# Macaron transformer layer: two expert mixtures around multi-head attention

A Trainium2 kernel in raw Bass, and a series of changes to it. Each change is traced through the code, then its result is given.

The kernel keeps the activations `x` in SBUF and runs two laps of a capacity-limited mixture of 64 experts with a shared expert, with attention over 64 batch-and-head units between them. The tensor engine transposes chunks, routes tokens, and forms projections, scores and expert products in PSUM; the scalar and vector engines take the results out, often as a high and a low half for a three-product matmul. The pool engine does small SBUF arithmetic and the gathers and scatters of expert rows, and the sync engine issues most loads and stores. Each engine runs its own instruction stream, and counting semaphores such as `lo_done`, `x_added` and `v_sum` order the streams and guard the double buffers and shared PSUM banks. On the vector engine a `Chain` semaphore also orders dependent instructions of the same queue.

## The inputs

The reference program's inputs, by name, type and shape:

~~~text
L0_attn_x: float32 [4, 512, 256]
L0_attn_wq_codes: float32 [256, 2048]
L0_attn_wq_scales: float32 [8, 2048]
L0_attn_bq: float32 [2048]
L0_attn_wk_codes: float32 [256, 2048]
L0_attn_wk_scales: float32 [8, 2048]
L0_attn_bk: float32 [2048]
L0_attn_wv_codes: float32 [256, 2048]
L0_attn_wv_scales: float32 [8, 2048]
L0_attn_bv: float32 [2048]
L0_attn_wo_codes: float32 [2048, 256]
L0_attn_wo_scales: float32 [64, 256]
L0_attn_bo: float32 [256]
L0_ffn_router_w: float32 [64, 256]
L0_ffn_router_bias: float32 [64]
L0_ffn_gate_w: float32 [64, 64, 256]
L0_ffn_up_w: float32 [64, 64, 256]
L0_ffn_down_w: float32 [64, 256, 64]
L0_ffn_sh_gate_w: float32 [2, 256, 256]
L0_ffn_sh_up_w: float32 [2, 256, 256]
L0_ffn_sh_down_w: float32 [2, 256, 256]
~~~

## The kernel

This version passes the check below. Parts that the changes do not touch are left out, as marked.

~~~python
from contextlib import ExitStack
import numpy as np
import concourse.bass as bass
from concourse import mybir
F32 = mybir.dt.float32
F32R = mybir.dt.float32r
I32 = mybir.dt.int32
BF16 = mybir.dt.bfloat16
ACT = mybir.ActivationFunctionType
ALU = mybir.AluOpType
X = mybir.AxisListType.X
P = 128
D = 256
DC = D // P
N = 2048
NT = N // P
E = 64
K = 4
F = 64
CAP = 32
SH = 512
SM = SH // P
EPS = 1e-5
CH = 512
NCH = N // CH
EG = 4
NG = E // EG
ROW = D + E
H = 16
B = 4
S = 512
HD = 128
BLK = 32
U = H * B
PAIRS = H // 2
SCALE = 1.0 / float(np.sqrt(np.float32(HD)))
RAWS, XGS, YS, ZS = 5, 4, 3, 4
ZPIECES = 4
RANK = 16384.0
LOW, LOWER = -3.0e38, -3.2e38
def f32(ap):
    return ap.bitcast(F32)
class Chain:
    def __init__(self, eng, sem):
        self.eng, self.sem, self.n = eng, sem, 0
    def did(self, ins):
        self.n += 1
        ins.then_inc(self.sem, 1)
    def wait(self):
        self.eng.wait_ge(self.sem, self.n)
class Place:
    def __init__(self, nc, ctx):
        self.nc, self.ctx = nc, ctx
    def keep(self, name, shape, dt=F32):
        return self.ctx.enter_context(self.nc.sbuf_tensor(name, shape, dt))
    def start_map(self, size):
        slab = self.ctx.enter_context(self.nc.sbuf_tensor("map", [P, size // 4], F32))
        self.base = self.nc.sbuf_base - size
        self.end = size
        return slab
    def at(self, offset, name, shape, dt=F32):
        size = int(np.prod(shape[1:])) * (2 if dt == BF16 else 4)
        assert offset + size <= self.end, (name, offset, size, self.end)
        return self.nc.alloc_sbuf_tensor_at(name, shape, dt, offset=self.base + offset)
    def banks(self, names):
        with ExitStack() as ctx:
            return [ctx.enter_context(self.nc.psum_tensor(n, [P, 512], F32)) for n in names]
def pair_of(u):
    return u // (2 * B)
def batch_of(u):
    return (u % (2 * B)) // 2
def head_of(u):
    return 2 * pair_of(u) + u % 2
def mm3(pe, out, lhs, rhs, first, last):
    pe.matmul(out, lhs[0], rhs[0], start=first, stop=False)
    pe.matmul(out, lhs[0], rhs[1], start=False, stop=False)
    return pe.matmul(out, lhs[1], rhs[0], start=False, stop=last)
def macaron_layer(nc, a, out):
    rows = nc.dram_tensor("rows", (N, ROW), F32).ap()
    zrows = [nc.dram_tensor(f"zrows{n}", (K * N + NG * P, D), F32).ap() for n in range(2)]
    with ExitStack() as ctx:
# ... lines 82 to 171 left out
        ctx.enter_context(nc.psum_tensor("all_banks", [P, 8 * 512], F32))
# ... lines 173 to 178 left out
        sems = [nc.alloc_semaphore(name=n) for n in names.split()]
        q = dict(zip(names.split(), sems))
        def several(name, count):
            group = [nc.alloc_semaphore(name=f"{name}{s}") for s in range(count)]
            sems.extend(group)
            return group
# ... lines 185 to 187 left out
        def _():
            nc.clear_and_free_semaphores(sems)
            nc.all_engine_barrier()
        block = ctx.enter_context(nc.Block())
        CONSTS, JOBS, LOW_JOBS = 13, 8, 7
# ... lines 193 to 205 left out
        def job_bank(j):
            return prep_bank[j % 4][:, 0:DC * E] if j == 0 else prep_bank[j % 4][:]
        def xn_of(C):
            return axn if 4 <= C < 8 else xn[C % 4]
        def turn_bank(C):
            return tb if C < 4 else b_p
        def chunk_of(C):
            return C if C < 4 else C - 4
        def early(lap):
            return (10, 8)[lap]
        def raw_gu(s, k, which, h):
            return raw[s][:, which * 2 * D + h * D + k * P:which * 2 * D + h * D + (k + 1) * P]
        def raw_down(s, h, k):
            base = 4 * D + k * D + 2 * h * F
            return raw[s][:, base:base + 2 * F]
        @block.tensor
        def _(pe):
# ... lines 223 to 231 left out
            def turn(C):
# ... lines 233 to 246 left out
                for h in range(2):
                    if 0 < C < 4:
                        pe.wait_ge(q["lo_done"], 2 * (C - 1) + h + 1)
                    for t in range(2):
                        for d in range(DC):
# ... lines 252 to 254 left out
            def router(C):
                c = chunk_of(C)
                pe.wait_ge(q["lo_done"], 2 * C + 2)
                if C == 0:
                    pe.wait_ge(q["p_lo"], 1)
# ... lines 260 to 267 left out
            def gate_up(n):
# ... lines 269 to 276 left out
                if n % 16 == early(lap):
                    pe.wait_ge(q["sb_gu0"], NG * (lap + 1))
                    pe.wait_ge(q["sb_gu1"], NG * (lap + 1))
                    pe.wait_ge(q["sb_d"], NG * (lap + 1))
                    pe.wait_ge(q["ehid_done"], NG * (lap + 1))
                if n >= 2:
                    pe.wait_ge(q["hid_ready"], n - 1)
# ... lines 284 to 288 left out
            def down(c):
                lap = c // NCH
                pe.wait_ge(q["hlo_done"], SM * (c + 1))
                if c == 0:
                    pe.wait_ge(q["lo_done"], 2 * NCH)
                elif c == NCH:
                    pe.wait_ge(q["o_lo"], U)
                    pe.wait_ge(q["ax_added"], 2 * U)
                else:
                    pe.wait_ge(q["x_added"], 2 * c)
                if c % NCH >= 2:
                    pe.wait_ge(q["sb_x"], NG * (lap + 1))
# ... lines 301 to 308 left out
            def turn_mask(lap):
                pe.wait_ge(q["mask_ready"], NCH * (lap + 1))
                pe.wait_ge(q["sh_done"], NCH * (lap + 1))
                for i in range(NT // 2):
                    ins = pe.transpose(rl[i // 4][:, (i % 4) * P:(i % 4 + 1) * P],
# ... lines 314 to 316 left out
            def rank(lap):
                pe.wait_ge(q["consts"], CONSTS)
                for b in range(2):
                    pe.wait_ge(q["maskT_sb"], 2 * lap + b + 1)
                    pe.matmul(rl[b][:], rank_w[:], maskT[:, b * 512:(b + 1) * 512], start=True, stop=True
                              ).then_inc(q["kidx_done"], 1)
            def candidates(lap):
                pe.wait_ge(q["first_done"], lap + 1)
                for b in range(2):
                    ins = pe.matmul(rl0[0:E, b * CAP:(b + 1) * CAP], ident[:, b * E:(b + 1) * E], first[:],
                                    start=True, stop=True)
                ins.then_inc(q["cand_done"], 1)
            def table(lap):
                pe.wait_ge(q["top_done"], lap + 1)
                for j in range(EG):
                    ins = pe.matmul(rl1[j * CAP:(j + 1) * CAP, 0:NG], top[:], selj[:, j, :], start=True, stop=True)
                ins.then_inc(q["tab_done"], 1)
            def turn_expert(G):
                lap, g, r = G // NG, G % NG, G % RAWS
                if g == 0:
                    pe.wait_ge(q["hid_ready"], 16 * lap + early(lap))
                    pe.wait_ge(q["x_added"], 2 * (NCH * lap + early(lap) // SM))
                    pe.wait_ge(q["idx_ready"], lap + 1)
                pe.wait_ge(raw_in[r], 64 * (G // RAWS + 1))
                pe.wait_ge(q["sb_gu0"], G)
                pe.wait_ge(q["sb_gu1"], G)
                for k in range(DC):
# ... lines 344 to 347 left out
                    ins.then_inc(q["turned"], 1)
                pe.wait_ge(q["sb_d"], G)
                for h in range(2):
                    for k in range(DC):
# ... lines 352 to 358 left out
            def expert_in(G):
# ... lines 360 to 362 left out
                pe.wait_ge(q["sb_x"], G + 1)
                pe.wait_ge(q["ehid_done"], G)
                for k in range(DC):
                    for e in range(EG):
                        gu = guT[s][:, k, :].rearrange("p (w e f) -> p w e f", w=2, e=EG)[:, :, e, :]
                        ins = pe.matmul(b_act[e * CAP:(e + 1) * CAP, 0:2 * F], xgT[s][:, k, e * CAP:(e + 1) * CAP], gu,
                                        start=(k == 0), stop=(k == DC - 1))
                ins.then_inc(q["act_done"], 1)
            def expert_hidden(G):
                pe.wait_ge(q["ehid_done"], G + 1)
                pe.wait_ge(q["sb_h"], G)
                pe.transpose(b_h[:, 0:P], ehid[G % 2][:].rearrange("p h f -> p (h f)"), ident[:]).then_inc(q["h_turned"], 1)
            def expert_out(G):
                s = G % 2
                pe.wait_ge(q["sb_h"], G + 1)
                pe.wait_ge(q["sb_d"], G + 1)
                pe.wait_ge(q["y_sb"], G)
                for h in range(2):
                    ins = pe.matmul(b_y[h * 2 * CAP:(h + 1) * 2 * CAP, 0:D], ehT[s][:, h * 2 * CAP:(h + 1) * 2 * CAP],
                                    dT[s][:, h, :], start=True, stop=True)
                ins.then_inc(q["y_done"], 1)
            def experts(lap):
                turn_expert(NG * lap)
                for g in range(NG):
                    G = NG * lap + g
                    expert_in(G)
                    if g + 1 < NG:
                        turn_expert(G + 1)
                    if g > 0:
                        expert_out(G - 1)
                    expert_hidden(G)
                expert_out(NG * lap + NG - 1)
            def project(bank, n, u):
                b0, h = batch_of(u) * S, u % 2
                for d in range(DC):
                    ins = mm3(pe, bank[:], [t[:, 2 * n + d, h * HD:(h + 1) * HD] for t in w[pair_of(u) % 2]],
                              [t[:, d, b0:b0 + S] for t in xT], d == 0, d == DC - 1)
                return ins
            def queries(u):
                if u % (2 * B) == 0:
                    pe.wait_ge(q["aw_ready"], 2 * pair_of(u) + 2)
                if u < 2 * B:
                    pe.wait_ge(q["lo_done"], 2 * (4 + max(batch_of(u), u % 2)) + 2)
                if u > 0:
                    pe.wait_ge(q["v_sum"], u)
                project(b_p0, 0, u).then_inc(q["q_done"], 1)
            def keys_of(u):
                if u > 0:
                    pe.wait_ge(q["k_lo"], u)
                project(b_p1, 1, u).then_inc(q["k_done"], 1)
            def values(n):
                pe.wait_ge(q["q_lo"], n + 1)
                for t in range(2):
                    t0 = batch_of(n) * S + (2 * (n % 2) + t) * P
                    for d in range(DC):
                        ins = mm3(pe, b_p0[:, t * D:(t + 1) * D], [u[:, d, t0:t0 + P] for u in xT],
                                  [u[:, 4 + d, :] for u in w[pair_of(n) % 2]], d == 0, d == DC - 1)
                ins.then_inc(q["v_done"], 1)
            def scores(u, i):
                if u == 0 and i < 2:
                    pe.wait_ge(q["hid_ready"], 15 + i)
# ... lines 424 to 438 left out
            def probs_values(u, kb):
# ... lines 440 to 442 left out
                if kb == 0:
                    if u > 0:
                        pe.wait_ge(q["o_lo"], u)
                    else:
                        pe.wait_ge(q["x_added"], 2 * NCH)
                h = u % 2
                ins = mm3(pe, b_o[:], [t[:, kb, h * HD:(h + 1) * HD] for t in v[(u // 2) % 2]], [t[:] for t in prT[kb % 2]],
# ... lines 450 to 573 left out
        def _(act):
# ... lines 575 to 581 left out
            def zero_out(piece):
                n = K * N // ZPIECES
                act.wait_ge(q["chain"], 1)
                act.dma_start(zrows[0][piece * n:(piece + 1) * n, :].rearrange("(p a r) d -> p a (r d)", p=P, r=4),
                              zero[:].unsqueeze(1).broadcast_to([P, n // P // 4, 4 * D])).then_inc(zeroed[0], 16)
            def normalise(C):
                act.wait_ge(q["nmr_ready"], C + 1)
# ... lines 589 to 604 left out
            def silu(n):
                act.wait_ge(q["gu_done"], n + 1)
                if n >= 2:
                    act.wait_ge(q["hid_ready"], n - 1)
                act.activation(sil[n % 2][:], gate[n % 2][:], ACT.Silu).then_inc(q["sil_done"], 1)
            def hidden_high(n):
                act.wait_ge(q["hid_ready"], n + 1)
                if n % SM == 0 and n > 0:
                    act.wait_ge(q["down_done"], 2 * (n // SM))
                act.activation(hT[0][:, n % SM, :], hid[n % 2][:], ACT.Copy).then_inc(q["hhi_done"], 1)
            def exp_weights(lap):
                act.wait_ge(q["sh_done"], NCH * (lap + 1))
                act.activation(ex[:], ex[:], ACT.Exp).then_inc(q["exp_done_w"], 1)
            def mask_out(lap):
                for b in range(2):
                    act.wait_ge(q["maskT_done"], 2 * lap + b + 1)
                    act.activation(maskT[:, b * 512:(b + 1) * 512], rl[b][:], ACT.Copy).then_inc(q["maskT_sb"], 1)
            def turned(G):
                s = G % 2
                act.wait_ge(q["turned"], 4 * G + 1)
                if G >= 2:
                    act.wait_ge(q["act_done"], G - 1)
                act.activation(guT[s][:, 0, :], b_gu[0][:], ACT.Copy).then_inc(q["sb_gu0"], 1)
# ... lines 628 to 633 left out
            def expert_silu(G):
                act.wait_ge(q["act_done"], G + 1)
                if G >= 2:
                    act.wait_ge(q["ehid_done"], G - 1)
                act.activation(esil[G % 2][:], b_act[:, 0:F], ACT.Silu).then_inc(q["esil_done"], 1)
            def expert_hidden(G):
                act.wait_ge(q["h_turned"], G + 1)
                if G >= 2:
                    act.wait_ge(q["y_done"], G - 1)
                act.activation(ehT[G % 2][:], b_h[:, 0:P], ACT.Copy).then_inc(q["sb_h"], 1)
# ... lines 644 to 649 left out
            def experts(lap):
                turned(NG * lap)
                gathered(NG * lap)
                for g in range(NG):
                    G = NG * lap + g
                    if g + 1 < NG:
                        turned(G + 1)
                    expert_silu(G)
                    if g + 1 < NG:
                        gathered(G + 1)
                    if g > 0:
                        expert_out(G - 1)
                    expert_hidden(G)
                expert_out(NG * lap + NG - 1)
            def queries(u):
                act.wait_ge(q["q_done"], u + 1)
                if u >= 2:
                    act.wait_ge(q["s_done"], 4 * (u - 1))
                h = head_of(u)
                act.activation(qT[u % 2][0][:], b_p0[:], ACT.Identity, bias=bq[:, h:h + 1]).then_inc(q["q_hi"], 1)
# ... lines 670 to 689 left out
            def turned_probs(u, kb):
                act.wait_ge(q["t_done"], 4 * u + kb + 1)
                if 4 * u + kb >= 2:
                    act.wait_ge(q["pv_done"], 4 * u + kb - 1)
                act.activation(prT[kb % 2][0][:], b_t[kb % 2][:], ACT.Copy).then_inc(q["pt_hi"], 1)
            def outputs(u):
                act.wait_ge(q["pv_done"], 4 * u + 4)
                if u >= 2:
                    act.wait_ge(q["out_done"], 2 * (u - 1))
                act.activation(oT[u % 2][0][:], b_o[:], ACT.Copy).then_inc(q["o_hi"], 1)
            def piece(n):
                silu(n)
                hidden_high(n)
# ... lines 703 to 801 left out
        def _(dve):
            own = Chain(dve, q["chain"])
            def low_job(j):
                dve.wait_ge(q["p_hi"], j + 1)
                hi, lo = job_out(j)
                dve.tensor_tensor(lo, job_bank(j), f32(hi), ALU.subtract).then_inc(q["p_lo"], 1)
            def statistics(C):
                tiles = range((4 * C) % NT, (4 * C) % NT + 4)
                if C < 4:
                    dve.wait_ge(x_in[C], 16)
                elif C < 8:
                    dve.wait_ge(q["x_added"], 2 * (C - 4) + 2)
                    dve.wait_ge(q["x_done"], 4 * (C - 4) + 4)
                else:
                    dve.wait_ge(q["ax_added"], 2 * (U - 2 * B + 2 * (C - 8) + 2))
                for i in tiles:
                    own.did(dve.bn_stats(stats[:, i, :], x[:, i, :]))
                own.wait()
                for i in tiles:
                    own.did(dve.bn_aggr(mv[:, i, :], stats[:, i, :]))
                own.wait()
                i = tiles[0]
                dve.tensor_scalar(veps[:, i:i + 4], mv[:, i:i + 4, 1], EPS, None, ALU.add).then_inc(q["veps_ready"], 1)
            def shift(C):
                t = slice((4 * C) % NT, (4 * C) % NT + 4)
                dve.wait_ge(q["rstd_ready"], C + 1)
                if C >= 4:
                    dve.wait_ge(q["xn_ready"], C - 3)
                dve.scalar_tensor_tensor(out=nmr[:, t], in0=mv[:, t, 0], scalar=-1.0, in1=rstd[:, t], op0=ALU.mult,
                                         op1=ALU.mult).then_inc(q["nmr_ready"], 1)
            def low(C):
                for h in range(2):
                    qd = 2 * (C % 4) + h
                    dve.wait_ge(q["hi_done"], 2 * C + h + 1)
                    hi, lo = (t[:, :, qd * 2 * P:(qd + 1) * 2 * P] for t in xT)
                    dve.tensor_tensor(lo, turn_bank(C)[h][:].rearrange("p (c t) -> p c t", c=DC), f32(hi), ALU.subtract
                                      ).then_inc(q["lo_done"], 1)
            def pads():
                for s in range(2):
                    own.did(dve.memset(lgb[s][:, :, E:E + 4], LOW))
            def route(C):
                c = chunk_of(C)
                s, t = c % 2, slice((4 * C) % NT, (4 * C) % NT + 4)
                dve.wait_ge(q["lg_done"], c + 1)
                lg = rl[c % 2][:, 0:4 * E].rearrange("p (t e) -> p t e", t=4)
                own.did(dve.tensor_tensor(lgb[s][:, :, 0:E], lg, rbias[:].unsqueeze(1).broadcast_to([P, 4, E]), ALU.add))
                own.did(dve.tensor_reduce(mx[:, t], lg, X, ALU.max))
                own.wait()
                dve.tensor_tensor(ex[:, t, :], lg, mx[:, t].unsqueeze(2).broadcast_to([P, 4, E]), ALU.subtract
                                  ).then_inc(q["sh_done"], 1)
                for i in range(4):
                    own.did(dve.max(best[:, t.start + i, :], lgb[s][:, i, :]))
                own.wait()
                own.did(dve.memset(best[:, t, K:8], LOW))
                own.wait()
                for i in range(4):
                    own.did(dve.match_replace(lgr[s][:, i, :], best[:, t.start + i, :], lgb[s][:, i, :], LOWER))
                own.wait()
                dve.tensor_tensor(mask[:, t, :], lgb[s][:, :, 0:E], lgr[s][:, :, 0:E], ALU.not_equal
                                  ).then_inc(q["mask_ready"], 1)
            def hidden(n):
                dve.wait_ge(q["sil_done"], n + 1)
                if n >= 2:
                    dve.wait_ge(q["hlo_done"], n - 1)
                dve.tensor_tensor(hid[n % 2][:], up[n % 2][:], sil[n % 2][:], ALU.mult).then_inc(q["hid_ready"], 1)
            def add_shared(c):
                if c == 2 * NCH - 1:
                    dve.wait_ge(q["x_done"], 2 * NT)
                for o in range(2):
                    dve.wait_ge(q["down_done"], 2 * c + o + 1)
                    i = (4 * c) % NT + 2 * o
                    xs = x[:, i:i + 2, :].rearrange("p a b -> p (a b)")
                    dve.scalar_tensor_tensor(out=xs, in0=tb[o][:], scalar=0.5, in1=xs, op0=ALU.mult, op1=ALU.add
                                             ).then_inc(q["x_added"], 1)
            def sum_weights(lap):
                dve.wait_ge(q["masked"], lap + 1)
                own.did(dve.tensor_reduce(esum[:], ex[:], X, ALU.add))
                own.wait()
                dve.reciprocal(rsum_w[:], esum[:]).then_inc(q["sum_ready"], 1)
            def rank_keys(lap):
                dve.wait_ge(q["consts"], CONSTS)
                for b in range(2):
                    dve.wait_ge(q["kidx_done"], 2 * lap + b + 1)
                    dve.tensor_tensor(keys[:, b * 512:(b + 1) * 512], down_t[:, b * 512:(b + 1) * 512], rl[b][:],
                                      ALU.subtract).then_inc(q["keys_done"], 1)
                dve.wait_ge(q["keys_done"], 2 * lap + 2)
            def first_keys(n):
                best8 = first[:, 8 * n:8 * n + 8]
                ins = dve.max(best8, keys[:])
                if n == CAP // 8 - 1:
                    ins.then_inc(q["first_done"], 1)
                else:
                    own.did(ins)
                    own.wait()
                    own.did(dve.match_replace(keys[:], best8, keys[:], 0.0))
                    own.wait()
            def top_keys(lap):
                dve.wait_ge(q["cand_done"], lap + 1)
                own.did(dve.tensor_copy(cand[:], rl0[0:E, 0:2 * CAP]))
                own.wait()
                for n in range(CAP // 8):
                    best8 = top[:, 8 * n:8 * n + 8]
                    ins = dve.max(best8, cand[:])
                    if n == CAP // 8 - 1:
                        ins.then_inc(q["top_done"], 1)
                    else:
                        own.did(ins)
                        own.wait()
                        own.did(dve.match_replace(cand[:], best8, cand[:], 0.0))
                        own.wait()
            def indices(lap):
                dve.wait_ge(q["tab_done"], lap + 1)
                own.did(dve.tensor_scalar(slot_f[:], rl1[:, 0:NG], -1.0, RANK + 4.0 * N + 3.0, ALU.mult, ALU.add))
                own.wait()
                own.did(dve.tensor_tensor(slot_i[:], slot_f[:], dump[:], ALU.min))
                own.did(dve.tensor_scalar(slot_t[:], slot_f[:], float(K * N - 1), None, ALU.min))
                own.wait()
                dve.tensor_single_scalar(tok_i[:], slot_t[:], 2, ALU.arith_shift_right).then_inc(q["idx_ready"], 1)
            def turned(G):
                s = G % 2
                dve.wait_ge(q["turned"], 4 * G + 2)
                if G >= 2:
                    dve.wait_ge(q["act_done"], G - 1)
                dve.tensor_copy(guT[s][:, 1, :], b_gu[1][:]).then_inc(q["sb_gu1"], 1)
            def turned_down(G):
                s = G % 2
                dve.wait_ge(q["turned"], 4 * G + 3)
                if G >= 2:
                    dve.wait_ge(q["y_done"], G - 1)
                dve.tensor_copy(dT[s][:].rearrange("p h d -> p (h d)"), b_d[:]).then_inc(q["sb_d"], 1)
            def slot_weights(G):
                s, g = G % 2, G % NG
                dve.wait_ge(xg_in[G % XGS], 16 * (G // XGS + 1))
                if G >= 2:
                    dve.wait_ge(q["ws_ready"], G - 1)
                own.did(dve.tensor_tensor(wtmp[s][:], xg[G % XGS][:, D:ROW], sel[:, 60 - EG * g:60 - EG * g + E], ALU.mult))
                own.wait()
                dve.tensor_reduce(ws[:, g:g + 1], wtmp[s][:], X, ALU.add).then_inc(q["ws_ready"], 1)
            def expert_hidden(G):
                s = G % 2
                dve.wait_ge(q["esil_done"], G + 1)
                if G >= 2:
                    dve.wait_ge(q["h_turned"], G - 1)
                for h in range(2):
                    ins = dve.scalar_tensor_tensor(out=ehid[s][:, h, :], in0=b_act[:, F:2 * F], scalar=par[:, h:h + 1],
                                                   in1=esil[s][:], op0=ALU.mult, op1=ALU.mult)
                ins.then_inc(q["ehid_done"], 1)
            def experts(lap):
                turned(NG * lap)
                turned_down(NG * lap)
                slot_weights(NG * lap)
                for g in range(NG):
                    G = NG * lap + g
                    if g + 1 < NG:
                        turned(G + 1)
                    expert_hidden(G)
                    if g + 1 < NG:
                        turned_down(G + 1)
                        slot_weights(G + 1)
            def combine(I):
                zi, lap, i = z[I % ZS], I // NT, I % NT
                dve.wait_ge(z_in[I % ZS], 16 * (I // ZS + 1))
                own.did(dve.tensor_tensor(zi[:, 0:2 * D], zi[:, 0:2 * D], zi[:, 2 * D:4 * D], ALU.add))
                own.wait()
                own.did(dve.tensor_tensor(zi[:, 0:D], zi[:, 0:D], zi[:, D:2 * D], ALU.add))
                own.wait()
                dve.wait_ge(q["x_added"], 2 * (NCH * lap + i // 4 + (0 if I >= 2 * NT - 4 else 1)))
                dve.tensor_tensor(x[:, i, :], x[:, i, :], zi[:, 0:D], ALU.add).then_inc(q["x_done"], 1)
            def queries(u):
                h = head_of(u)
                dve.wait_ge(q["q_hi"], u + 1)
                dve.scalar_tensor_tensor(out=qT[u % 2][1][:], in0=b_p0[:], scalar=bq[:, h:h + 1],
                                         in1=f32(qT[u % 2][0][:]), op0=ALU.add, op1=ALU.subtract).then_inc(q["q_lo"], 1)
            def keys_of(u):
                h = head_of(u)
                dve.wait_ge(q["k_hi"], u + 1)
                dve.scalar_tensor_tensor(out=kT[u % 2][1][:], in0=b_p1[:], scalar=bk[:, h:h + 1],
                                         in1=f32(kT[u % 2][0][:]), op0=ALU.add, op1=ALU.subtract).then_inc(q["k_lo"], 1)
            def values(n):
                dve.wait_ge(q["v_done"], n + 1)
                dve.wait_ge(bv_in[pair_of(n) % 2], 16 * (pair_of(n) // 2 + 1))
                if n >= 2:
                    dve.wait_ge(q["v_lo"], n - 1)
                dve.tensor_tensor(vs[n % 2][:], b_p0[:].rearrange("p (t f) -> p t f", t=2),
                                  bvb[pair_of(n) % 2][:].unsqueeze(1).broadcast_to([P, 2, 2 * HD]), ALU.add
                                  ).then_inc(q["v_sum"], 1)
            def maxima(u, i):
                dve.wait_ge(q["s_done"], 4 * u + i + 1)
                if 4 * u + i >= 2:
                    dve.wait_ge(q["nmax_ready"], 4 * u + i - 1)
                dve.tensor_scalar(junk[i % 2][:], b_s[i % 2][:], -SCALE, None, ALU.mult, ALU.min,
                                  accum_out=nmax[:, u % 2, i:i + 1]).then_inc(q["nmax_ready"], 1)
            def probs(u, i):
                dve.wait_ge(q["pt_hi"], 4 * u + i + 1)
                dve.tensor_tensor(prT[i % 2][1][:], b_t[i % 2][:], f32(prT[i % 2][0][:]), ALU.subtract).then_inc(q["pt_lo"], 1)
            def sums(u):
                if u >= 4:
                    dve.wait_ge(q["ax_added"], 2 * (u - 3))
                dve.reciprocal(rinv[:, u % 4, :], rsum[:, u % 2, :]).then_inc(q["rinv_ready"], 1)
            def outputs(u):
                dve.wait_ge(q["o_hi"], u + 1)
                dve.tensor_tensor(oT[u % 2][1][:], b_o[:], f32(oT[u % 2][0][:]), ALU.subtract).then_inc(q["o_lo"], 1)
            def add(u, o):
                if u < 2 * B:
                    dve.wait_ge(q["bo_added"], batch_of(u) + 1)
                dve.wait_ge(q["out_done"], 2 * u + o + 1)
                for t in range(2):
                    i = 2 * o + t
                    xs = x[:, batch_of(u) * 4 + i, :]
                    ins = dve.scalar_tensor_tensor(out=xs, in0=b_out[:, t * D:(t + 1) * D],
                                                   scalar=rinv[:, u % 4, i:i + 1], in1=xs, op0=ALU.mult, op1=ALU.add)
                ins.then_inc(q["ax_added"], 1)
            own.did(dve.memset(zero[:], 0.0))
            own.did(dve.memset(mhalf[:], -0.5))
            for e in range(EG):
                for h in range(2):
                    own.did(dve.memset(par[e * CAP:(e + 1) * CAP, h:h + 1], 1.0 if e % 2 == h else 0.0))
            own.did(dve.memset(sel[:], 0.0))
            own.wait()
            for e in range(EG):
                own.did(dve.memset(sel[e * CAP:(e + 1) * CAP, 60 + e:61 + e], 0.5))
            pads()
            own.wait()
            dve.wait_ge(q["in_rb"], 32)
            statistics(0)
            low_job(0)
            shift(0)
            statistics(1)
            low_job(1)
            shift(1)
            low_job(2)
            low(0)
            for j in range(3, LOW_JOBS):
                low_job(j)
            statistics(2)
            route(0)
            shift(2)
            low(1)
            statistics(3)
            hidden(0)
            shift(3)
            route(1)
            low(2)
# ... lines 1045 to 1099 left out
            for u in range(U):
# ... lines 1101 to 1130 left out
                if u == 0:
                    combine(10)
                    combine(11)
                    statistics(6)
                    shift(6)
                if u == 1:
                    combine(12)
                    combine(13)
                    low(6)
                if u == 2:
                    combine(14)
                    combine(15)
                    statistics(7)
                    shift(7)
                if u == 3:
                    low(7)
                if u == U - 5:
                    statistics(8)
                if u == U - 4:
                    shift(8)
                if u == U - 3:
                    statistics(9)
                if u == U - 2:
                    shift(9)
                    own.wait()
                    pads()
                    own.wait()
                    route(8)
                if u == U - 1:
                    route(9)
            outputs(U - 1)
            add(U - 2, 1)
            statistics(10)
            shift(10)
            add(U - 1, 0)
            add(U - 1, 1)
            statistics(11)
            low(10)
            hidden(16)
            shift(11)
            hidden(17)
            route(10)
# ... lines 1173 to 1208 left out
        def _(pool):
            own = Chain(pool, q["consts"])
            def then(ins):
                own.did(ins)
                own.wait()
            def power(C):
                t = slice((4 * C) % NT, (4 * C) % NT + 4)
                pool.wait_ge(q["veps_ready"], C + 1)
                if C >= 4:
                    pool.wait_ge(q["xn_ready"], C - 3)
                pool.tensor_tensor(rstd[:, t], veps[:, t], mhalf[:], ALU.pow).then_inc(q["rstd_ready"], 1)
            def hidden_low(n):
                pool.wait_ge(q["hhi_done"], n + 1)
                if n % SM == 0 and n > 0:
                    pool.wait_ge(q["down_done"], 2 * (n // SM))
                pool.tensor_tensor(hT[1][:, n % SM, :], hid[n % 2][:], f32(hT[0][:, n % SM, :]), ALU.subtract
                                   ).then_inc(q["hlo_done"], 1)
            def masked(lap):
                pool.wait_ge(q["exp_done_w"], lap + 1)
                pool.wait_ge(q["mask_ready"], NCH * (lap + 1))
                pool.tensor_tensor(ex[:], ex[:], mask[:], ALU.mult).then_inc(q["masked"], 1)
            def weighted(lap):
                pool.wait_ge(q["sum_ready"], lap + 1)
                pool.tensor_tensor(ex[:], ex[:], rsum_w[:].unsqueeze(2).broadcast_to([P, NT, E]), ALU.mult).then_inc(q["w_ready"], 1)
            def gather(G):
                lap, g = G // NG, G % NG
# ... lines 1235 to 1252 left out
            def scale_weights(p, part):
                n = 2 * p + part
                pool.wait_ge(q["aw_in"], 16 * 6 * (n + 1))
                pool.tensor_tensor(raw_c[:], raw_c[:], raw_s[:], ALU.mult).then_inc(q["w_mul"], 1)
            def high_weights(p, part):
                s, n, t = p % 2, 2 * p + part, slice(4 * part, 4 * part + 4)
                pool.wait_ge(q["w_mul"], n + 1)
                if p == 0:
                    pool.wait_ge(q["w_out"], 16)
                elif p == 1:
                    pool.wait_ge(q["x_done"], NT)
                else:
                    pool.wait_ge(q["out_done"], 2 * 2 * B * (p - 1))
                pool.tensor_copy(w[s][0][:, t, :], raw_c[:]).then_inc(q["w_hi"], 1)
            def low_weights(p, part):
                s, n, t = p % 2, 2 * p + part, slice(4 * part, 4 * part + 4)
                pool.wait_ge(q["w_hi"], n + 1)
                pool.tensor_tensor(w[s][1][:, t, :], raw_c[:], f32(w[s][0][:, t, :]), ALU.subtract).then_inc(q["aw_ready"], 1)
            def add_bias(b):
                pool.wait_ge(q["in_rb"], 32)
                pool.wait_ge(q["xn_ready"], 4 + b + 1)
                pool.tensor_tensor(x[:, 4 * b:4 * b + 4, :], x[:, 4 * b:4 * b + 4, :], bo[:].unsqueeze(1).broadcast_to([P, 4, D]),
                                   ALU.add).then_inc(q["bo_added"], 1)
            def values(n):
                g, half = n // 2, n % 2
                pool.wait_ge(q["v_hi"], n + 1)
                hi, lo = (t[:, 2 * half:2 * half + 2, :].rearrange("p t f -> p (t f)") for t in v[g % 2])
                pool.tensor_tensor(lo, vs[half][:].rearrange("p t f -> p (t f)"), f32(hi), ALU.subtract).then_inc(q["v_lo"], 1)
# ... lines 1281 to 1320 left out
            for n in range(10, 15):
                hidden_low(n)
                if n == 12:
                    power(4)
            hidden_low(15)
            add_bias(0)
            power(5)
            add_bias(1)
            values(0)
            power(6)
            values(1)
            add_bias(2)
            for n in range(2, U):
                if n == 4:
                    power(7)
                values(n)
                if n == 4:
                    add_bias(3)
                if n % (2 * B) in (4, 5) and pair_of(n) + 1 < PAIRS:
                    scale_weights(pair_of(n) + 1, n % (2 * B) - 4)
                    high_weights(pair_of(n) + 1, n % (2 * B) - 4)
                    low_weights(pair_of(n) + 1, n % (2 * B) - 4)
                if n == U - 4:
                    power(8)
                if n == U - 2:
                    power(9)
            for C in (10, 11):
                power(C)
            for n in range(16, 21):
                hidden_low(n)
            masked(1)
            hidden_low(21)
            hidden_low(22)
            weighted(1)
            hidden_low(23)
            for g in range(XGS):
                gather(NG + g)
            for g in range(NG):
                if g + XGS < NG:
                    gather(NG + g + XGS)
                scatter(NG + g)
            for n in range(24, 32):
                hidden_low(n)
        @block.sync
        def _(sp):
            def load(G):
# ... lines 1367 to 1369 left out
                for k, name in enumerate(("gate_w", "up_w")):
                    src = a[name][g * EG:(g + 1) * EG, :, :].rearrange("e f d -> (e f) d").rearrange("(h p) d -> p h d", p=P)
                    sp.dma_start(raw[r][:, k * 2 * D:(k + 1) * 2 * D].rearrange("p (h d) -> p h d", h=2), src
                                 ).then_inc(raw_in[r], 16)
                for k in range(DC):
                    src = a["down_w"][g * EG:(g + 1) * EG, k * P:(k + 1) * P, :].rearrange("e p f -> p e f")
                    sp.dma_start(raw[r][:, 4 * D + k * D:4 * D + (k + 1) * D].rearrange("p (e f) -> p e f", e=EG), src
                                 ).then_inc(raw_in[r], 16)
            def load_x(b):
                sp.dma_start(x[:, 4 * b:4 * b + 4, :], a["x"][b].rearrange("(i p) d -> p i d", p=P)).then_inc(x_in[b], 16)
            def store_rows(C):
                sp.wait_ge(q["xn_ready"], C + 1)
                sp.dma_start(rows.rearrange("(c t p) r -> c p t r", t=4, p=P)[C % 4, :, :, 0:D], xn[C % 4][:]
                             ).then_inc(rows_out[C % 4], 16)
            def store_weights(lap):
                sp.wait_ge(q["w_ready"], lap + 1)
                sp.dma_start(rows.rearrange("(i p) r -> p i r", p=P)[:, :, D:ROW], ex[:]).then_inc(q["w_out"], 16)
            def zero_out(piece):
                n = K * N // ZPIECES
                sp.dma_start(zrows[1][piece * n:(piece + 1) * n, :].rearrange("(p a r) d -> p a (r d)", p=P, r=4),
                             zero[:].unsqueeze(1).broadcast_to([P, n // P // 4, 4 * D])).then_inc(zeroed[1], 16)
            def load_z(I):
                lap, i = I // NT, I % NT
# ... lines 1393 to 1396 left out
                if I >= ZS:
                    sp.wait_ge(q["x_done"], I - ZS + 1)
                sp.dma_start(z[I % ZS][:], zrows[lap][i * 4 * P:(i + 1) * 4 * P, :].rearrange("(p k) d -> p (k d)", k=K)
                             ).then_inc(z_in[I % ZS], 16)
# ... lines 1401 to 1408 left out
            def load_qk(p):
                if p > 0:
                    sp.wait_ge(q["aw_ready"], 2 * p)
                projection(p, 0, "wq")
                projection(p, 2, "wk")
# ... lines 1414 to 1423 left out
            def load_bias(p):
                if p > 1:
                    sp.wait_ge(q["v_sum"], 2 * B * (p - 1))
                sp.dma_start(bvb[p % 2][:], a["bv"][p * 2 * HD:(p + 1) * 2 * HD].partition_broadcast(P)
                             ).then_inc(bv_in[p % 2], 16)
            load_x(0)
            sp.dma_start(raw_r[:], a["router_w"]).then_inc(q["in_r"], 16)
            sp.dma_start(rbias[:], a["router_bias"].partition_broadcast(P)).then_inc(q["in_rb"], 16)
            sp.dma_start(raw_g[:], a["sh_gate_w"].rearrange("s (m p) d -> p (s m) d", p=P)).then_inc(q["in_g"], 16)
            load_x(1)
# ... lines 1434 to 1437 left out
            for i, b in enumerate(("bq", "bk")):
                sp.dma_start(raw_b[:, i, :], a[b].rearrange("(h d) -> h d", d=HD)).then_inc(q["in_b"], 16)
            sp.dma_start(bo[:], a["bo"].partition_broadcast(P)).then_inc(q["in_rb"], 16)
            load_x(3)
            for C in range(3):
# ... lines 1443 to 1478 left out
            for I in range(NT, 2 * NT):
                load_z(I)
                if I >= NT + ZS and I < 2 * NT:
                    i = I - NT - ZS
                    if i < 8:
                        sp.dma_start(view[i, :, :], x[:, i, :]).then_inc(q["stored"], 16)
            sp.wait_ge(q["x_done"], NT + 12)
            sp.wait_ge(q["x_added"], 2 * (NCH + 3))
            for i in range(8, 12):
                sp.dma_start(view[i, :, :], x[:, i, :]).then_inc(q["stored"], 16)
            sp.wait_ge(q["x_done"], 2 * NT)
            for o in range(2):
                sp.wait_ge(q["x_added"], 2 * NCH * 2 - 1 + o)
                for i in (12 + 2 * o, 13 + 2 * o):
                    sp.dma_start(view[i, :, :], x[:, i, :]).then_inc(q["stored"], 16)
            sp.wait_ge(q["stored"], 16 * NT)
NAMES = [("x", "L0_attn_x")] + [(f"{w}_{t}", f"L0_attn_{w}_{t}") for w in ("wq", "wk", "wv", "wo") for t in ("codes", "scales")] \
# ... lines 1496 to 1498 left out
def kernel(**inputs):
# ... lines 1500 to 1503 left out
    for short, name in NAMES:
        arr = np.ascontiguousarray(inputs[name])
        arrays[f"in_{short}"] = arr
        args[short] = nc.dram_tensor(f"in_{short}", arr.shape, mybir.dt.from_np(arr.dtype), kind="ExternalInput").ap()
    out = nc.dram_tensor("out", (B, S, D), F32, kind="ExternalOutput").ap()
# ... lines 1509 to 1512 left out
~~~

## The check

Each version is built for the chip and then run in the instruction-level simulator with its race detector on. The run must end, and the outputs must be finite and agree with the reference within bounds. A version can fail by a data race (a PSUM bank conflict among them), a semaphore race, a deadlock, NaN or inf, wrong values, a read of memory that it has not written, or a refusal by the build. The simulator fills memory that was never written with NaN and refuses most reads of bytes that still belong to an earlier tile.

## Change 1, to the kernel above

~~~diff
--- before.py
+++ after.py
@@ -402,7 +402,7 @@
                 if u % (2 * B) == 0:
                     pe.wait_ge(q["aw_ready"], 2 * pair_of(u) + 2)
                 if u < 2 * B:
-                    pe.wait_ge(q["lo_done"], 2 * (4 + max(batch_of(u), u % 2)) + 2)
+                    pe.wait_ge(q["lo_done"], 2 * (4 + batch_of(u)) + 2)
                 if u > 0:
                     pe.wait_ge(q["v_sum"], u)
                 project(b_p0, 0, u).then_inc(q["q_done"], 1)
~~~

The change makes `queries(u)` wait on `lo_done` for the chunk of its own batch only, which lowers the threshold for `u == 1`. Two things are to be checked: whether every `xT` column that `queries(1)` and `keys_of(1)` read is written before their matmuls, and whether all reads of chunk 5's transposes in `b_p` end before those matmuls overwrite `b_p0` and `b_p1`.

With `S` = 512, `project` reads `t[:, d, b0:b0 + S]`, and `b0` is 0 for unit 1. `low(C)` writes 256 columns at each `qd = 2 * (C % 4) + h`, so columns 0 to 511 belong to chunk 4. Each `low` adds two to `lo_done`, and 10 covers chunks 0 to 4. The columns that unit 1 reads are written.

`turn_bank(5)` is `b_p`, so chunk 5's transposes stand in `b_p0` and `b_p1`. The scalar engine copies the high half out and raises `hi_done`; `low(5)`, which waits for that, then reads the banks and brings `lo_done` to 12. The kernel above waits for 12 in `queries(1)`, so `turn(5)` precedes `queries(1)` on the tensor queue.

The new threshold of 10 is already met by `low(4)`. The other wait, `v_sum` at 1, reports that the sums of `values(0)` were taken. `queries(0)` and `values(0)` also write `b_p0` without waiting for `lo_done` 12, so in the passing kernel `turn(5)` comes after them, and these sums say nothing of chunk 5. The matmuls of `queries(1)` can thus write `b_p0` while the scalar engine's copy still reads it. The Trainium skill's page "PSUM — Partial Sum Buffer" says the hardware does not arbitrate two engines on one bank and quadrant.

Verdict: it fails with a data race.

Result: the version failed with a data race.

~~~text
PsumBankConflict: PSUM bank conflict (core 0): Activation READ(b_p0) and the earlier PE WRITE(b_p0) both use PSUM bank 6, partitions 0-31, and nothing orders them: the earlier instruction is PE instruction #1010 and engine Activation is only synchronized with PE instructions through #1004. Two engines may not access one 2048-byte PSUM bank within the same 32-partition quadrant at the same time, reads included and whether or not their bytes overlap (here partitions 0-127 on PE and 0-127 on Activation): the bank is one single-ported RAM per partition and the hardware does not arbitrate. On trn2 the NEFF runs to completion and NRT reports TRAINIUM_NC_ERROR_TYPE_PSUM_COLLISION (NRT_EXEC_COMPLETED_WITH_ERR, code 1004), a colliding read can return corrupted data and a colliding Activation or DVE write is mostly dropped; measured for every pairing of a PE write, an Activation read or write and a DVE read or write in one block, clean across quadrants and across banks. Order the two with a semaphore wait, or put them on different banks. (neuron-cc's scheduler fences such pairs, in a pass concourse does not run; Tile serializes the accesses to each PSUM bank.)
[cut]
~~~

## Change 2, to the kernel above

~~~diff
--- before.py
+++ after.py
@@ -965,7 +965,7 @@
                 own.wait()
                 own.did(dve.tensor_tensor(zi[:, 0:D], zi[:, 0:D], zi[:, D:2 * D], ALU.add))
                 own.wait()
-                dve.wait_ge(q["x_added"], 2 * (NCH * lap + i // 4 + (0 if I >= 2 * NT - 4 else 1)))
+                dve.wait_ge(q["x_added"], 2 * min(NCH * lap + i // 4 + 1, NCH * lap + 3 if i >= 12 else 99))
                 dve.tensor_tensor(x[:, i, :], x[:, i, :], zi[:, 0:D], ALU.add).then_inc(q["x_done"], 1)
             def queries(u):
                 h = head_of(u)
~~~

The change rewrites the `x_added` threshold in `combine`, which lowers it from 8 to 6 for tiles 12 to 15 of the first lap. Two things are to be checked: whether `add_shared(3)` is known to have finished writing `x[:, 12:16, :]` before `combine(12)` to `combine(15)` touch it, and whether the threshold for every other tile of both laps is what its add needs.

For lap 0 and `i >= 12` the `min` gives 3, so the wait is for 6, while `add_shared(3)` raises `x_added` to 7 and 8. `combine(12)` stands at the end of iteration 1. Directly after the loop comes `outputs(U - 1)`, which needs all `probs` of the last unit, so a unit's `probs` are issued by the end of its own iteration. `probs(0, 2)` waits for `pt_hi` 3. `turned_probs(0, 2)` gives that after `pv_done` 1, and `probs_values(0, 0)` stands behind `pe.wait_ge(q["x_added"], 2 * NCH)`, which is 8. Both adds of `add_shared(3)` are therefore complete before any of the four tiles is touched.

For tiles 0 to 11 the 99 drops out. The thresholds are 2, 4 and 6 in lap 0 and 10, 12 and 14 in lap 1, each including the chunk's own two adds. Tiles 12 to 15 of lap 1 get 14, the value the old expression gave. There `add_shared(7)` comes after the combines, held by `dve.wait_ge(q["x_done"], 2 * NT)`.

Verdict: it passes the check.

Result: the version passed the check.

## Change 3, on top of change 2

~~~diff
--- before.py
+++ after.py
@@ -865,8 +865,6 @@
                     dve.wait_ge(q["hlo_done"], n - 1)
                 dve.tensor_tensor(hid[n % 2][:], up[n % 2][:], sil[n % 2][:], ALU.mult).then_inc(q["hid_ready"], 1)
             def add_shared(c):
-                if c == 2 * NCH - 1:
-                    dve.wait_ge(q["x_done"], 2 * NT)
                 for o in range(2):
                     dve.wait_ge(q["down_done"], 2 * c + o + 1)
                     i = (4 * c) % NT + 2 * o
~~~

The change removes the wait on `x_done` that `add_shared` made before the last chunk of the second lap. Two things are to be checked: whether the stores of tiles 12 to 15 in `sync` follow both updates of `x`, and whether the writes of `x[:, 12:16, :]` by `combine(28)` to `combine(31)` are known to be complete before `add_shared(7)` reads those tiles.

After `sp.wait_ge(q["x_done"], 2 * NT)` the sync engine waits for `x_added` at `2 * NCH * 2 - 1 + o`, which is 15 and then 16. `x_done` at 32 counts every `combine`, and 15 and 16 are the two adds of `add_shared(7)`. The stores follow both updates.

In the version it starts from, `add_shared(7)` waited for `x_done` 32, which `combine` raises on the same queue, so `combine(28)` to `combine(31)` precede it. Now it stops only at `down_done` 15 and 16. Tiles 12 to 14 are covered, because `combine(31)` calls `own.wait()` for vector adds issued after those writes.

The write of tile 15 signals only `x_done`, and the add with `o` = 1 reads tiles 14 and 15 without waiting for it. The Trainium skill's page "VectorE: DVE Perf Modes" says the drain does not make such a read safe. It also records that one intervening vector op removed the staleness measured; the `o` = 0 add intervenes, so by that measurement a chip is unharmed and the race detector's rule is what breaks.

Verdict: it fails with a data race.

Result: the version failed with a data race.

~~~text
RaceCondition: Single-core race (core 0)
READ(x) without proper synchronization with prior op WRITE(x) which is DVE instruction #1742, but this READ is only synchronized with DVE instructions through #1741.
Prior Instruction I-15837 : DVE TensorTensor wait:S[x_added]>=14 out=[dt.float32@x_set+3840:[[4096, 128], [1, 256]]] in=[dt.float32@x_set+3840:[[4096, 128], [1, 256]], dt.float32@z3_67_set:[[1024, 128], [1, 256]]] op=AluOpType.add  update:S[x_done]++1
[cut]
~~~

## Change 4, to the kernel above

~~~diff
--- before.py
+++ after.py
@@ -1146,7 +1146,6 @@
                     low(7)
                 if u == U - 5:
                     statistics(8)
-                if u == U - 4:
                     shift(8)
                 if u == U - 3:
                     statistics(9)
~~~

The change moves `shift(8)` on the vector engine from the end of iteration `U - 4` to the end of iteration `U - 5`, directly after `statistics(8)`. Two things are to be checked: whether the vector engine issues its `values(U - 4)` before it waits in `shift(8)`, and whether `v_hi` and then `power(8)` can follow without any signal the vector engine gives only after `shift(8)`.

`U - 5` is 59, and `shift(8)` waits for `rstd_ready` 9. `power(8)` follows the pool's `values(60)`, which waits for `v_hi` 61. At `u == 2`, `shift(7)` needs `power(7)`, which the pool issues only after `values(3)` and its `v_hi` 4. The vector engine's `values(3)` therefore precedes the end of iteration 2, so `values(u + 1)` is issued before the steps at the end of iteration `u`. `values(60)` is thus issued ahead of iteration 59's `statistics(8)` and `shift(8)`.

That `values(60)` brings `v_sum` to 61, which the copy behind `v_hi` 61 needs. The wait at `u == 2` also shows that the copy for `values(u + 1)` needs no signal that the vector engine gives after iteration `u`. On the scalar queue this copy precedes `normalise(8)`: the latter waits for `nmr_ready` 9 from `shift(8)`, which in the kernel above already depends on `v_hi` 61. On the pool queue nothing stands between `values(59)` and `values(60)`, since 59 % 8 is 3, and after `values(60)` the weight steps are skipped, since `pair_of(60) + 1` is 8. `power(8)` then needs `veps_ready` 9, given by `statistics(8)` just before the shift, and `xn_ready` 5, which `add_bias(0)` has already waited for. Nothing the vector engine signals after `shift(8)` is required.

Verdict: it passes the check.

Result: the version passed the check.
